# A change to a kernel

A Trainium2 kernel in raw Bass. Each change is traced through the code before it is run; then its result is given, and at the end why.

## The inputs

From the reference program:

~~~python
kernel_name = 'mk_xattn_ffn_d2_seqx_r8_d917f8'
~~~

The reference program's inputs, by name, type and shape:

~~~text
x: float32 [32, 128, 128]
ctx_1024: float32 [32, 77, 128]
mask_SxS2_bk1: bool [128, 77]
mask_BxS2_bf0: bool [32, 77]
L0_xattn_Wq: float32 [128, 128]
L0_xattn_bq: float32 [128]
L0_xattn_Wk: float32 [128, 128]
L0_xattn_bk: float32 [128]
L0_xattn_Wv: float32 [128, 128]
L0_xattn_bv: float32 [128]
L0_xattn_Wo: float32 [128, 128]
L0_xattn_bo: float32 [128]
L0_ffn_Wg: float32 [8, 128]
L0_ffn_W1: float32 [8, 128, 512]
L0_ffn_W2: float32 [8, 512, 128]
L1_xattn_q_w: float32 [128, 128]
L1_xattn_q_b: float32 [128]
L1_xattn_k_w: float32 [128, 128]
L1_xattn_k_b: float32 [128]
L1_xattn_v_w: float32 [128, 128]
L1_xattn_v_b: float32 [128]
L1_xattn_o_w: float32 [128, 128]
L1_xattn_o_b: float32 [128]
L1_ffn_gate_w: float32 [8, 128]
L1_ffn_gate_b: float32 [8]
L1_ffn_w1: float32 [8, 128, 176]
L1_ffn_b1: float32 [8, 176]
L1_ffn_w3: float32 [8, 128, 176]
L1_ffn_b3: float32 [8, 176]
L1_ffn_w2: float32 [8, 176, 128]
L1_ffn_b2: float32 [8, 128]
L1_ffn_sw1: float32 [128, 176]
L1_ffn_sb1: float32 [176]
L1_ffn_sw3: float32 [128, 176]
L1_ffn_sb3: float32 [176]
L1_ffn_sw2: float32 [176, 128]
L1_ffn_sb2: float32 [128]
~~~

## The kernel

This version passes the check below. Parts that the changes do not touch are left out, as marked.

~~~python
from contextlib import ExitStack
import numpy as np
import concourse.bass as bass
from concourse import mybir
F32 = mybir.dt.float32
BF16 = mybir.dt.bfloat16
U8 = mybir.dt.uint8
U32 = mybir.dt.uint32
ALU = mybir.AluOpType
ACT = mybir.ActivationFunctionType
AX = mybir.AxisListType
B, T, D = 32, 128, 128
TK = 77
H, DH = 16, 8
G, J = 4, 4
SCALE = DH ** -0.5
WINDOW = 64
EPS = 1e-5
NP = B // 2
GK = J * TK
VC = DH + 1
VW = H * VC
VN = 128
VM = H * (VW + VC)
MASKED = -1e30
E0, F0 = 8, 512
E1, F1 = 8, 176
E = E0
N = B * T
NB = (E1 + 1) * 2 * F1
NBP = 96
SLOTS = 2 * N // 128 + E
PAST = SLOTS - 2 * N // 128
REGION = N + 128
SHARED = E * REGION + PAST * 128
RW = 132
C_ID, C_HM, C_GM, C_BAND, C_COS, C_SIN = 0, 128, 132, 136, 216, 344
C_HALF, C_EPS, C_BEFORE, C_BACK, C_SLOT, C_FIRST, C_E = 472, 476, 480, 608, 616, 688, 696
C_END = 704
# ... lines 40 to 61 left out
    def __init__(self, sem):
        self.sem, self.base, self.n = sem, 0, 0
    def turn(self, done=None):
        if done is None:
            self.base, self.n = self.base + self.n, 0
        else:
            self.entry, self.per_turn = self.base + self.n, self.n
            self.base, self.n = self.entry + done * self.per_turn, 0
    def leave(self, count):
        assert self.n == self.per_turn
        self.base, self.n = self.entry + count * self.per_turn, 0
    def mark(self, ins):
        self.n += 1
        ins.then_inc(self.sem, 1)
    def wait(self, eng):
        eng.wait_ge(self.sem, self.base + self.n)
    def then(self, eng, ins):
        self.mark(ins)
        self.wait(eng)
def attention(nc, st, layer, w):
    rope = layer == 1
    copies = 3 if rope else 2
    with ExitStack() as ctx:
        def sb(name, shape, dt=F32):
            return ctx.enter_context(nc.sbuf_tensor(f"{name}_{layer}", shape, dt))
        def pb(name, shape, dt=F32):
            return ctx.enter_context(nc.psum_tensor(f"{name}_{layer}", shape, dt))
        def sem(name):
            return ctx.enter_context(nc.semaphore(f"{name}_{layer}"))
# ... lines 91 to 93 left out
        W = sb("W", [128, len(names), 128])
# ... lines 95 to 114 left out
        both = sb("both", [128, 2, E], BF16)
# ... lines 116 to 165 left out
        S = pb("S", [128, G, 512])
# ... lines 167 to 171 left out
        Qp, Qrp = M1[:, 256:512], M1[:, 0:256]
        Kp, Krp = S[:, 0, GK:GK + 2 * TK], S[:, 1, GK:GK + 2 * TK]
        Vp = [S[0:TK, 2, GK:GK + 128], S[0:TK, 3, GK:GK + 128]]
        consts_in = sem("consts_in")
        ctx_in = sem("ctx_in")
        vm_set = sem("vm_set")
        masks_set = sem("masks_set")
        counts_ready = sem("counts_ready")
        mv_ready = sem("mv_ready")
        rstd_ready = sem("rstd_ready")
        xn_ready = sem("xn_ready")
        xT_ready = sem("xT_ready")
        xT_copied = sem("xT_copied")
        q_ready = sem("q_ready")
        qexp_ready = sem("qexp_ready")
        kv_ready = sem("kv_ready")
        k_copied = sem("k_copied")
        v_copied = sem("v_copied")
        kexp_ready = sem("kexp_ready")
        vm_ready = sem("vm_ready")
        s_ready = sem("s_ready")
        sub_done = sem("sub_done")
        exp_done = sem("exp_done")
        pt_ready = sem("pt_ready")
        pt_copied = sem("pt_copied")
        pv_done = sem("pv_done")
        norm_done = sem("norm_done")
        anT_ready = sem("anT_ready")
        aT_copied = sem("aT_copied")
        y_ready = sem("y_ready")
        bo_added = sem("bo_added")
        res_done = sem("res_done")
        dve_step = sem("dve_step")
        pool_step = sem("pool_step")
        mv_set = sem("mv_set")
        idx_set = sem("idx_set")
        xr_ready = sem("xr_ready")
        spread_done = sem("spread_done")
        lg_ready = sem("lg_ready")
        lg_read = sem("lg_read")
        shift_ready = sem("shift_ready")
        prob_ready = sem("prob_ready")
        both_ready = sem("both_ready")
        rank_ready = sem("rank_ready")
        rank_copied = sem("rank_copied")
        pos_ready = sem("pos_ready")
        scattered = sem("scattered")
        filled = sem("filled")
        if rope:
            shared_out = sem("shared_out")
            results_in = sem("results_in")
            weighted = sem("weighted")
            x_taken = sem("x_taken")
        maps_done = sem("maps_done")
        n_const = 16 * (5 if rope else 4 + 4)
        rows = w["rows"]
        FULL = 3
        def turns(body, eng, steps=None):
            for i in range(FULL + 1):
                if steps:
                    steps.turn()
                body(i)
            with eng.Fori(FULL + 1, NP - 2) as i:
                if steps:
                    steps.turn(i - (FULL + 1))
                body(i)
            if steps:
                steps.leave(NP - 2 - (FULL + 1))
            for i in range(NP - 2, NP + 3):
                if steps:
                    steps.turn()
                body(i)
        def live(p):
            return not isinstance(p, int) or 0 <= p < NP
        def wait(eng, s, value):
            if not isinstance(value, int) or value > 0:
                eng.wait_ge(s, value)
        def fill_up(eng, experts):
            eng.wait_ge(st["maps_ready"], layer + 1)
            for e in experts:
                count = 128 * (1 if e < E - 1 else 1 + PAST)
                first = nc.s_assert_within(eng.value_load(st["fill"][0:1, e:e + 1]), 0, (e + 1) * REGION - 128,
                                           skip_runtime_bounds_check_because="a region has room for all the tokens")
                eng.dma_start(rows[bass.ds(first, count), :], st["filling"][e * 128:e * 128 + count, :]).then_inc(filled, 16)
        block = ctx.enter_context(nc.Block())
        @block.sync
        def _(sp):
            def load_ctx(j):
                wait(sp, kv_ready, j)
                sp.dma_start(ctxT[:, :], st["ctxT_dram"][:, bass.ds(j * (2 * TK), 2 * TK)]).then_inc(ctx_in, 16)
            def load_results(j):
                wait(sp, weighted, j)
                for k in range(2):
                    sp.dma_start(yc[:, k, :, :], w["results"][k * N:(k + 1) * N, :].rearrange("(b p) d -> p b d", p=128)
                                 [:, bass.ds(2 * j, 2), :]).then_inc(results_in, 16)
            def store_shared(p):
                sp.wait_ge(spread_done, p + 1)
                sp.wait_ge(idx_set, p + 1)
                sp.dma_start(rows[bass.ds(p * 256 + SHARED, 256), :].rearrange("(s p) d -> p s d", p=128),
                             out_rows[:, :, 2, :]).then_inc(shared_out, 16)
            sp.dma_start(W[:, :, :], w["W"]).then_inc(consts_in, 16)
            sp.dma_start(cols[:, :], w["cols"]).then_inc(consts_in, 16)
            sp.dma_start(bo[:, :], w["bo"].partition_broadcast(128)).then_inc(consts_in, 16)
            sp.dma_start(bv[:, :], w["bv"].partition_broadcast(128)).then_inc(consts_in, 16)
            load_ctx(0)
            if rope:
                sp.dma_start(gb[:, :], w["gb"].partition_broadcast(128)).then_inc(consts_in, 16)
                load_results(0)
                load_results(1)
            else:
                sp.dma_start(am8[:, :], w["am"]).then_inc(consts_in, 16)
                sp.dma_start(amT8[:, :], w["amT"]).then_inc(consts_in, 16)
                sp.dma_start(pad8[:, :], w["pad"].partition_broadcast(128)).then_inc(consts_in, 16)
                sp.dma_start(padT8[:, :], w["padT"]).then_inc(consts_in, 16)
                for b0, b1 in ((2, 8), (8, B)):
                    sp.dma_start(st["x"][:, b0:b1, :], st["x_dram"][:, b0:b1, :]).then_inc(st["x_in"], 16)
            load_ctx(1)
            for dst, src in w["prefetch"]:
                sp.dma_start(dst, src).then_inc(st["weights_in"], 16)
            if not rope:
                sp.wait_ge(st["bias_split"], 1)
                sp.dma_start(st["parts_dram"].rearrange("k (p n) -> p k n", p=NBP), st["bias_parts"][:, :, :])\
                    .then_inc(st["bias_out"], 16)
                sp.wait_ge(st["bias_out"], 16)
                sp.dma_start(st["parts"][:, :], st["parts_dram"]).then_inc(st["bias_in"], 16)
            def turn(i):
                if live(i) and live(i + 2):
                    if rope:
                        load_results(i + 2)
                    load_ctx(i + 2)
                if rope and live(i - 3):
                    store_shared(i - 3)
            turns(turn, sp)
            if rope:
                sp.wait_ge(shared_out, 16 * NP)
            fill_up(sp, range(E - 1, E // 2 - 1, -1))
            sp.wait_ge(scattered, 64 * NP)
            sp.wait_ge(filled, 16 * E)
        @block.gpsimd
        def _(pool):
            steps = Steps(pool_step)
            steps.then(pool, nc.gpsimd.memset(vm[:, :, :], 0.0))
            for s in range(2):
                last = nc.gpsimd.memset(vm[:, s, 0:H * (VW + VC)].rearrange("k (h c) -> k h c", h=H)[:, :, DH:VC], 1.0)
            last.then_inc(vm_set, 1)
            pool.wait_ge(vm_set, 1)
            nc.gpsimd.memset(mv[:, :, :], 1.0).then_inc(mv_set, 1)
            pool.wait_ge(mv_set, 1)
            nc.gpsimd.memset(out_rows[:, :, :, :], 0.0).then_inc(mv_set, 1)
            nc.gpsimd.memset(onesb[:, :], 1.0).then_inc(mv_set, 1)
            pool.wait_ge(consts_in, n_const)
            pool.wait_ge(st["consts_in"], st["n_consts"])
            if rope:
                for s in range(2):
                    last = nc.gpsimd.tensor_copy(bias_qk[:, s, :], cst[:, C_BAND:C_BAND + TK])
                last.then_inc(masks_set, 1)
            def norms(i):
                pool.wait_ge(mv_ready, i + 2)
                steps.then(pool, nc.gpsimd.tensor_tensor(vare[:, :], mv[:, :, 1], cst[:, C_EPS:C_EPS + 4], ALU.add))
                nc.gpsimd.tensor_tensor(rstd[:, :], vare[:, :], cst[:, C_HALF:C_HALF + 4], ALU.pow).then_inc(rstd_ready, 1)
            def scatter(p):
                pool.wait_ge(idx_set, p + 1)
                pool.wait_ge(spread_done, p + 1)
                pool.wait_ge(pos_ready, p + 1)
                steps.mark(nc.gpsimd.tensor_tensor(
                    goes[:, :, :], goes[:, :, :],
                    st["onward"][:, 0:2 * copies].rearrange("p (s c) -> p s c", s=2), ALU.add))
                for s in range(2):
                    for k in range(2):
                        nc.gpsimd.indirect_dma_start(rows[:, :], bass.IndirectOffsetOnAxis(posi[:, k, s:s + 1], 0),
                                                     out_rows[:, s, k, :], None).then_inc(scattered, 16)
            def keys(j):
                pool.wait_ge(k_copied, j + 1)
                k2 = kT[:, :].rearrange("p (s k) -> p s k", s=2)
                if rope:
                    kr2 = krT[:, :].rearrange("p (s k) -> p s k", s=2)
                    tab = [cst[:, c:c + TK].unsqueeze(1).broadcast_to([128, 2, TK]) for c in (C_COS, C_SIN)]
                    steps.mark(nc.gpsimd.tensor_tensor(kcos[:, :, :], k2, tab[0], ALU.mult))
                    steps.then(pool, nc.gpsimd.tensor_tensor(ksin[:, :, :], kr2, tab[1], ALU.mult))
                    steps.then(pool, nc.gpsimd.tensor_tensor(kro[:, :, :], kcos[:, :, :], ksin[:, :, :], ALU.add))
                    k2 = kro[:, :, :]
                for s in range(2):
                    n = j * 2 + s
                    wait(pool, s_ready, n - 1)
                    if not rope:
                        pool.wait_ge(masks_set, 1)
                        steps.mark(nc.gpsimd.tensor_tensor(
                            bias_qk[:, s, :], negA[:, :], negP[:, bass.ds(n * TK, TK)], ALU.add))
                    nc.gpsimd.tensor_tensor(
                        kexp[:, s, :, :], k2[:, s, :].unsqueeze(1).broadcast_to([128, J, TK]),
                        cst[:, C_HM:C_HM + J].unsqueeze(2).broadcast_to([128, J, TK]), ALU.mult).then_inc(kexp_ready, 1)
            def index(p):
                wait(pool, scattered, 64 * p)
                if rope:
                    wait(pool, shared_out, 16 * p)
                steps.wait(pool)
                nc.gpsimd.tensor_tensor(out_rows[:, :, :, D:D + 1].bitcast(U32), goes[:, :, :].unsqueeze(3),
                                        st["zero"][:, 0:2 * copies].rearrange("p (s c) -> p s c", s=2).unsqueeze(3),
                                        ALU.add).then_inc(idx_set, 1)
            def padded_values(j, s):
                n = j * 2 + s
                pool.wait_ge(v_copied, j + 1)
                wait(pool, pv_done, n - 1)
                own = vm[:, s, 0:H * (VW + VC)].rearrange("k (h c) -> k h c", h=H)[:, :, 0:DH]
                nc.gpsimd.tensor_tensor(own, vs[:, s, :].rearrange("k (h d) -> k h d", d=DH),
                                        bv[0:TK, :].rearrange("k (h d) -> k h d", d=DH), ALU.add).then_inc(vm_ready, 1)
            def output_bias(j):
                pool.wait_ge(xn_ready, 2 * j + 2)
                xb = x[:, bass.ds(j * 2, 2), :]
                nc.gpsimd.tensor_tensor(xb, xb, bo[:, :].unsqueeze(1).broadcast_to([128, 2, D]), ALU.add).then_inc(bo_added, 1)
            def take_results(j):
                pool.wait_ge(weighted, j + 1)
                steps.then(pool, nc.gpsimd.tensor_tensor(yw[:, 0, :, :], yw[:, 0, :, :], yw[:, 1, :, :], ALU.add))
                xb = x[:, bass.ds(j * 2, 2), :]
                nc.gpsimd.tensor_tensor(xb, xb, yw[:, 0, :, :], ALU.add).then_inc(x_taken, 1)
            steps.then(pool, nc.gpsimd.tensor_copy(goes[:, :, :], st["dest"][:, :, 0:copies]))
            if rope:
                take_results(0)
                take_results(1)
            norms(-1)
            keys(0)
            output_bias(0)
            def turn(i):
                if live(i + 1) or live(i - 2):
                    norms(i)
                if live(i):
                    padded_values(i, 0)
                    padded_values(i, 1)
                if live(i - 3):
                    index(i - 3)
                if live(i + 1):
                    output_bias(i + 1)
                if rope and live(i) and live(i + 2):
                    take_results(i + 2)
                if live(i + 1):
                    keys(i + 1)
                if live(i - 3):
                    scatter(i - 3)
            turns(turn, pool, steps)
        @block.scalar
        def _(act):
            act.wait_ge(consts_in, n_const)
            def x_copy(i):
                act.wait_ge(xT_ready, i + 2)
                first, end = 0 if live(i + 1) else 2 * T, 4 * T if live(i - 2) else 2 * T
                nc.scalar.activation(xT[:, first:end], M1[:, first:end], ACT.Copy).then_inc(xT_copied, 1)
            def kv_copy(j):
                act.wait_ge(kv_ready, j + 1)
                wait(act, vm_ready, 2 * j)
                last = nc.scalar.activation(kT[:, :], Kp, ACT.Identity, bias=bias["k"])
                if rope:
                    last = nc.scalar.activation(krT[:, :], Krp, ACT.Identity, bias=bias["kr"])
                last.then_inc(k_copied, 1)
                for s in range(2):
                    last = nc.scalar.activation(vs[:, s, :], Vp[s], ACT.Copy)
                last.then_inc(v_copied, 1)
            def pt_copy(n, r):
                act.wait_ge(pt_ready, n * G + (r + 1))
                nc.scalar.activation(pT[:, r, :, :], ptp[r % 2][:, :, :], ACT.Copy).then_inc(pt_copied, 1)
            def exps(n, s):
                act.wait_ge(sub_done, n + 1)
                p = pr[:, s, :, :].rearrange("p h k -> p (h k)")
                nc.scalar.activation(p, p, ACT.Exp, scale=SCALE).then_inc(exp_done, 1)
            def at_copy(n):
                act.wait_ge(anT_ready, n + 1)
                nc.scalar.activation(aT[:, :], anTp, ACT.Copy).then_inc(aT_copied, 1)
            def rank_copy(p):
                act.wait_ge(rank_ready, p + 1)
                nc.scalar.activation(rank[:, :, :], rankp.rearrange("p (a e) -> p a e", e=E), ACT.Copy).then_inc(rank_copied, 1)
            def spread(p):
                act.wait_ge(xr_ready, p + 1)
                wait(act, scattered, 64 * p)
                if rope:
                    wait(act, shared_out, 16 * p)
                nc.scalar.activation(out_rows[:, :, :, 0:D], xr[:, :, :].unsqueeze(2).broadcast_to([128, 2, copies, D]),
                                     ACT.Copy).then_inc(spread_done, 1)
            def weigh(j):
                act.wait_ge(results_in, 32 * j + 32)
                wait(act, x_taken, j)
                for k in range(2):
                    for s in range(2):
                        last = nc.scalar.activation(yw[:, k, s, :], yc[:, k, s, :], ACT.Copy,
                                                    scale=st["wsel"][0][:, k, bass.ds(2 * j + s, 1)])
                last.then_inc(weighted, 1)
            def router_exp(p):
                act.wait_ge(shift_ready, p + 1)
                nc.scalar.activation(prob[:, :, :], shift[:, :, :], ACT.Exp).then_inc(prob_ready, 1)
            if rope:
                weigh(0)
                weigh(1)
            x_copy(-1)
            kv_copy(0)
            def turn(i):
                a, b = 2 * i, 2 * i + 1
                if live(i - 1):
                    at_copy(a - 2)
                if live(i - 1):
                    for r in range(G):
                        pt_copy(b - 2, r)
                if live(i):
                    exps(a, 0)
                if live(i - 3):
                    spread(i - 3)
                if rope and live(i) and live(i + 2):
                    weigh(i + 2)
                if live(i - 1):
                    at_copy(b - 2)
                if live(i - 3):
                    rank_copy(i - 3)
                if live(i + 1) or live(i - 2):
                    x_copy(i)
                if live(i):
                    for r in range(3):
                        pt_copy(a, r)
                if rope and live(i - 2):
                    router_exp(i - 2)
                if live(i + 1):
                    kv_copy(i + 1)
                if live(i):
                    pt_copy(a, 3)
                    exps(b, 1)
            turns(turn, act)
            if not rope:
                act.wait_ge(shift_ready, 1)
                nc.scalar.activation(top[:, 1, :], top[:, 0, :], ACT.Exp).then_inc(prob_ready, 1)
            fill_up(act, range(E // 2))
        @block.vector
        def _(dve):
            steps = Steps(dve_step)
            dve.wait_ge(consts_in, n_const)
            dve.wait_ge(st["consts_in"], st["n_consts"])
            if not rope:
                nc.vector.tensor_scalar(negA[:, :], am8[:, :], MASKED, None, ALU.mult)
                nc.vector.tensor_scalar(negP[:, :], pad8[:, :], MASKED, None, ALU.mult).then_inc(masks_set, 1)
                nc.vector.tensor_scalar(keepA[:, :], amT8[:, :], -1.0, 1.0, ALU.mult, ALU.add)
                nc.vector.tensor_scalar(keepP[:, :], padT8[:, :], -1.0, 1.0, ALU.mult, ALU.add).then_inc(masks_set, 1)
                dve.wait_ge(counts_ready, 1)
                steps.then(dve, nc.vector.tensor_scalar(some[:, :], Y[:, 0:B], 1.0, None, ALU.min))
                steps.then(dve, nc.vector.reciprocal(isome[:, :], some[:, :]))
                steps.then(dve, nc.vector.tensor_tensor(nz[:, :], some[:, :], isome[:, :], ALU.mult))
            def row(n):
                return x[:, bass.ds(n, 1), :].rearrange("p a d -> p (a d)")
            def norm_stats(p, at):
                for s in range(2):
                    last = nc.vector.bn_stats(stats[:, at + s, :], row(p * 2 + s))
                steps.mark(last)
            def norm_mean(at):
                for s in range(2):
                    last = nc.vector.bn_aggr(mv[:, at + s, :], stats[:, at + s, :])
                return last
            def norm_x(j):
                dve.wait_ge(rstd_ready, j + 1)
                for s in range(2):
                    nc.vector.tensor_scalar(xn[:, s, :], row(j * 2 + s), mv[:, s, 0:1], rstd[:, s:s + 1],
                                            ALU.subtract, ALU.mult).then_inc(xn_ready, 1)
            def router_x(p):
                dve.wait_ge(rstd_ready, p + 4)
                wait(dve, spread_done, p)
                wait(dve, xT_ready, p + 3)
                for s in range(2):
                    last = nc.vector.tensor_scalar(xr[:, s, :], row(p * 2 + s), mv[:, 2 + s, 0:1], rstd[:, 2 + s:3 + s],
                                                   ALU.subtract, ALU.mult)
                last.then_inc(xr_ready, 1)
            V = nc.vector
            back = cst[:, C_BACK:C_BACK + E]
            def over_e(a):
                return a.unsqueeze(2).broadcast_to([128, 2, E])
            def over_s(a):
                return a.unsqueeze(1).broadcast_to([128, 2, E])
            def do(ins):
                steps.then(dve, ins)
            def take_logits(p):
                dve.wait_ge(lg_ready, p + 1)
                logits = lgp.rearrange("p (s e) -> p s e", s=2)
                if rope:
                    V.tensor_copy(lg[:, :, :], logits).then_inc(lg_read, 1)
                    dve.wait_ge(lg_read, p + 1)
                    do(V.tensor_reduce(best[:, :], lg[:, :, :], AX.X, ALU.max))
                    V.tensor_tensor(shift[:, :, :], lg[:, :, :], over_e(best[:, :]), ALU.subtract).then_inc(shift_ready, 1)
                else:
                    V.tensor_scalar(key[:, :, :], logits, -1e38, None, ALU.max).then_inc(lg_read, 1)
            def softmax_logits(p):
                dve.wait_ge(prob_ready, p + 1)
                do(V.tensor_reduce(total[:, :], prob[:, :, :], AX.X, ALU.add))
                do(V.reciprocal(rtotal[:, :], total[:, :]))
                do(V.tensor_tensor(prob[:, :, :], prob[:, :, :], over_e(rtotal[:, :]), ALU.mult))
                do(V.tensor_tensor(key[:, :, :], prob[:, :, :], over_s(gb[:, :]), ALU.add))
                steps.mark(V.tensor_scalar(key[:, :, :], key[:, :, :], -1e38, None, ALU.max))
            def choose(p):
                if not rope:
                    dve.wait_ge(lg_read, p + 1)
# ... lines 563 to 579 left out
            def place(p):
                dve.wait_ge(rank_copied, p + 1)
                steps.mark(V.tensor_tensor(pos[:, :, :], rank[:, 0:2, :], over_s(carry[:, 0, :]), ALU.add))
                do(V.tensor_tensor(carry[:, 1, :], carry[:, 0, :], rank[:, 2, :], ALU.add))
                steps.mark(V.tensor_tensor(carry[:, 0, :], carry[:, 1, :], rank[:, 3, :], ALU.add))
                do(V.tensor_tensor(posk[:, :, :, :], oh[:, :, :, :], pos[:, :, :].unsqueeze(1).broadcast_to([128, 2, 2, E]),
                                   ALU.mult))
                do(V.tensor_reduce(posf[:, :, :], posk[:, :, :, :], AX.X, ALU.add))
                V.tensor_copy(posi[:, :, :], posf[:, :, :]).then_inc(pos_ready, 1)
# ... lines 589 to 609 left out
            def softmax_shift(n, s):
                dve.wait_ge(s_ready, n + 1)
                sc = S[:, :, 0:GK].rearrange("p g (j k) -> p g j k", k=TK)
                steps.then(dve, nc.vector.tensor_reduce(
                    mx[:, :].rearrange("p (g j) -> p g j", g=G), sc, AX.X, ALU.max))
                wait(dve, pv_done, n - 1)
                nc.vector.tensor_tensor(
                    pr[:, s, :, :].rearrange("p (g j) k -> p g j k", g=G), sc,
                    mx[:, :].rearrange("p (g j) -> p g j", g=G).unsqueeze(3).broadcast_to([128, G, J, TK]),
                    ALU.subtract).then_inc(sub_done, 1)
            def normalise(n, s):
                heads = O.rearrange("p (h c) -> p h c", h=H)
                dve.wait_ge(pv_done, n + 1)
                steps.then(dve, nc.vector.reciprocal(rden[:, :], heads[:, :, DH]))
                nc.vector.scalar_tensor_tensor(
                    an[:, s, :].rearrange("p (h d) -> p h d", d=DH), heads[:, :, 0:DH],
                    1.0 if rope else nz[:, bass.ds(n, 1)], rden[:, :].unsqueeze(2).broadcast_to([128, H, DH]),
                    ALU.mult, ALU.mult).then_inc(norm_done, 1)
            def residual(n, pair):
                dve.wait_ge(y_ready, n + 1)
                dve.wait_ge(bo_added, pair + 1)
                xb = x[:, bass.ds(n, 1), :].rearrange("p a d -> p (a d)")
                nc.vector.tensor_tensor(xb, xb, Y, ALU.add).then_inc(res_done, 1)
# ... lines 633 to 653 left out
            def turn(i):
                a, b = 2 * i, 2 * i + 1
                if live(i + 1):
                    if rope:
                        dve.wait_ge(x_taken, i + 2)
                    norm_stats(i + 1, 0)
                if live(i - 2):
                    dve.wait_ge(res_done, 2 * i - 2)
                    norm_stats(i - 2, 2)
                if live(i):
                    softmax_shift(a, 0)
                else:
                    steps.wait(dve)
                last = None
                if live(i + 1):
                    last = norm_mean(0)
                if live(i - 2):
                    last = norm_mean(2)
                if last:
                    last.then_inc(mv_ready, 1)
                if live(i - 3):
                    choose(i - 3)
                if live(i + 1):
                    norm_x(i + 1)
                if live(i - 2):
                    router_x(i - 2)
                if live(i - 1):
                    residual(a - 2, i - 1)
                    normalise(b - 2, 1)
                if live(i):
                    softmax_shift(b, 1)
                if live(i - 1):
                    residual(b - 2, i - 1)
                if live(i - 2):
                    take_logits(i - 2)
                if live(i - 3):
                    place(i - 3)
                if live(i + 1):
                    q_expand(i + 1)
                if live(i):
                    normalise(a, 0)
                if rope and live(i - 2):
                    softmax_logits(i - 2)
            turns(turn, dve, steps)
# ... lines 698 to 717 left out
            def by_slot(a):
                return a.unsqueeze(2).broadcast_to([128, SLOTS, E])
            def by_expert(a):
                return a.unsqueeze(1).broadcast_to([128, SLOTS, E])
# ... lines 722 to 736 left out
        def _(pe):
            pe.wait_ge(consts_in, n_const)
            pe.wait_ge(st["consts_in"], st["n_consts"])
            if not rope:
                pe.wait_ge(masks_set, 2)
# ... lines 742 to 776 left out
            def router_logits(p):
                pe.wait_ge(xT_copied, p + 4)
                for s in range(2):
                    last = nc.tensor.matmul(lgp[:, s * E:(s + 1) * E], xT[:, (2 + s) * T:(3 + s) * T], st["Wg"][layer][:, :],
                                            start=True, stop=True)
                last.then_inc(lg_ready, 1)
            def ranks(p, i):
                pe.wait_ge(both_ready, p + 1)
                pe.wait_ge(norm_done, 2 * i if live(i - 1) else B)
                pe.wait_ge(aT_copied, 2 * i - 1 if live(i - 1) else B)
                wait(pe, rank_copied, p)
                nc.tensor.matmul(rankp[:, 0:2 * E], beforeb[:, :], both[:, :, :], start=True, stop=False)
                nc.tensor.matmul(rankp[:, E:2 * E], onesb[:, :], both[:, 0, :], start=False, stop=True)
                nc.tensor.matmul(rankp[:, 2 * E:4 * E], onesb[:, :], both[:, :, :], start=True, stop=True).then_inc(rank_ready, 1)
            def scores(n, s, i):
                pe.wait_ge(qexp_ready, i + 1)
                pe.wait_ge(kexp_ready, n + 1)
                wait(pe, sub_done, n)
                if s == 0:
                    pe.wait_ge(v_copied, i + 1)
                for g in range(G):
                    out = S[:, g, 0:GK]
                    nc.tensor.matmul(out, qexp[:, s, g, :], kexp[:, s, :, :], start=True, stop=False)
                    last = nc.tensor.matmul(out, identb[:, :], bias_qk[:, s, :].unsqueeze(1).broadcast_to([128, J, TK]),
                                            start=False, stop=True)
                last.then_inc(s_ready, 1)
            def transpose_group(n, s, r):
                wait(pe, pt_copied, n * G + (r - 1))
                for j in range(J):
                    last = nc.tensor.transpose(ptp[r % 2][:, j, :], pr[:, s, r * J + j, :], ident)
                last.then_inc(pt_ready, 1)
            def value_group(n, s, r, i):
                if r == 0:
                    wait(pe, aT_copied, n)
                    if not s and live(i - 3):
                        pe.wait_ge(rank_copied, i - 2)
                pe.wait_ge(pt_copied, n * G + (r + 1))
# ... lines 814 to 835 left out
            def transpose_out(n, s):
                pe.wait_ge(norm_done, n + 1)
                nc.tensor.transpose(anTp, an[:, s, :], ident).then_inc(anT_ready, 1)
            def project_out(n, s, i):
                pe.wait_ge(aT_copied, n + 1)
                wait(pe, res_done, n)
                if s and (live(i + 1) or live(i - 2)):
                    pe.wait_ge(xT_copied, i + 2)
                elif not s:
                    wait(pe, qexp_ready, i + 1 if live(i) else NP)
                nc.tensor.matmul(Y, aT[:, :], wt["o"], start=True, stop=True).then_inc(y_ready, 1)
# ... lines 847 to 849 left out
            def turn(i):
                a, b = 2 * i, 2 * i + 1
                if live(i):
                    scores(a, 0, i)
                if live(i - 1):
                    transpose_out(a - 2, 0)
                    values(b - 2, 1, i, first=lambda: project_out(a - 2, 0, i))
                if live(i):
                    scores(b, 1, i)
                if live(i - 3):
                    ranks(i - 3, i)
                if live(i - 1):
                    transpose_out(b - 2, 1)
                if live(i + 1) or live(i - 2):
                    front_x(i)
                def last_products():
                    if live(i - 2):
                        router_logits(i - 2)
                    if live(i - 1):
                        project_out(b - 2, 1, i)
                if live(i):
                    values(a, 0, i, between=(lambda: front_qkv(i + 1)) if live(i + 1) else None, first=last_products)
                else:
                    last_products()
            turns(turn, pe)
def experts(nc, st, layer, w):
    two = layer == 1
    U = 4
    F = F1 if two else F0
    FC = 2 if two else 4
    UW = 2 * F if two else F
    NSH = B if two else 0
    NS = NSH + SLOTS
    NT = NS // U
    CH = B // U
    with ExitStack() as ctx:
        def sb(name, shape, dt=F32):
            return ctx.enter_context(nc.sbuf_tensor(f"{name}_e{layer}", shape, dt))
        def pb(name):
            return ctx.enter_context(nc.psum_tensor(f"{name}_e{layer}", [128, 4, 128], F32))
        def sem(name):
            return ctx.enter_context(nc.semaphore(f"{name}_e{layer}"))
# ... lines 892 to 912 left out
        hT_ready, hT_copied = sem("hT_ready"), sem("hT_copied")
        yp_ready, ys_ready = sem("yp_ready"), sem("ys_ready")
        ys_out = [sem(f"ys_out{s}") for s in range(U)]
        if two:
# ... lines 917 to 923 left out
        def wait(eng, s, value):
            if not isinstance(value, int) or value > 0:
                eng.wait_ge(s, value)
        def row(t, n):
            return t[:, bass.ds(n, 1), :].rearrange("p a d -> p (a d)")
        EDGE = SLOTS // U
        def turns(body, eng, steps=None):
            def loop(start, end, routed):
                with eng.Fori(start, end) as i:
                    if steps:
                        steps.turn(i - start)
                    body(i, routed)
                if steps:
                    steps.leave(end - start)
            def peeled(i):
                if steps:
                    steps.turn()
                body(i, None)
            peeled(0)
            peeled(1)
            if two:
                loop(2, EDGE - 1, True)
                peeled(EDGE - 1)
                peeled(EDGE)
                peeled(EDGE + 1)
                loop(EDGE + 2, NT - 1, False)
            else:
                loop(2, NT - 1, True)
            peeled(NT - 1)
            peeled(NT)
        def live(n):
            return not isinstance(n, int) or 0 <= n < NS
        def chunk(i, routed):
            if not two or routed or (routed is None and not EDGE < i <= EDGE + CH):
                return None
            return i - (EDGE + 1)
        def ready_slots(c):
            return c * U + (SLOTS + U)
        def is_routed(n, routed):
            return n < SLOTS if routed is None else routed
        def expert(eng, n, routed):
            if not is_routed(n, routed):
                return E
            return nc.s_assert_within(eng.value_load(emap[0:1, bass.ds(n, 1)]), 0, E - 1,
                                      skip_runtime_bounds_check_because="VectorE bounds the map's entries by E - 1")
        def reuse(i):
            return 16 * i
        block = ctx.enter_context(nc.Block())
        @block.sync
        def _(sp):
            def load(n, s, routed):
                if n is not s:
                    wait(sp, xsT_ready, n - (U - 1))
                    if is_routed(n - U if isinstance(n, int) else n, routed):
                        wait(sp, xi_copied, n - (U - 1))
                if is_routed(n, routed):
                    r = nc.s_assert_within(sp.value_load(rowmap[0:1, bass.ds(n, 1)]), 0, SHARED - 128,
                                           skip_runtime_bounds_check_because="the map's rows are those of its experts' tiles")
                else:
                    r = n * 128 + (SHARED - SLOTS * 128)
                sp.dma_start(xs[:, s, :], rows[bass.ds(r, 128), :]).then_inc(xs_in[s], 16)
            for s in range(U):
                load(s, s, None)
            def load_results(c):
                if isinstance(c, int) and c == 0:
                    for s in range(U):
                        sp.wait_ge(ys_out[s], 16 * SLOTS // U)
                wait(sp, results_in, 32 * c)
                for k in range(2):
                    sp.dma_start(yg[:, k, bass.ds(c * U, U), :], results[k * N:(k + 1) * N, :].rearrange("(b p) d -> p b d", p=128)
                                 [:, bass.ds(c * U, U), :]).then_inc(results_in, 16)
            def store(c):
                sp.wait_ge(x_done, c + 1)
                sp.dma_start(st["out_dram"][:, bass.ds(c * U, U), :], x[:, bass.ds(c * U, U), :]).then_inc(st["x_out"], 16)
            def turn(i, routed):
                c = chunk(i, routed)
                if c is not None:
                    if isinstance(c, int) and c == 0:
                        load_results(0)
                    if not isinstance(c, int) or c + 1 < CH:
                        load_results(c + 1)
                for s in range(U):
                    if live(U * i + s + U):
                        load(U * i + U + s, s, routed)
                if c is not None and not (isinstance(c, int) and c == 0):
                    store(c - 1)
            turns(turn, sp)
            if two:
                store(CH - 1)
                sp.wait_ge(st["x_out"], 16 * CH)
            else:
                for s in range(U):
                    sp.wait_ge(ys_out[s], 16 * SLOTS // U)
        @block.gpsimd
        def _(pool):
            if two:
                nc.gpsimd.memset(h[:, :, :], 0.0).then_inc(h_set, 1)
                pool.wait_ge(h_set, 1)
                nc.gpsimd.memset(h[:, :, F:F + 1], 1.0).then_inc(h_set, 1)
            def send(s):
                nc.gpsimd.indirect_dma_start(results[:, :], bass.IndirectOffsetOnAxis(xi[:, s:s + 1], 0), ys[:, s, :], None)\
                    .then_inc(ys_out[s], 16)
            def note(n, s, i, results_of):
                wait(pool, ys_out[s], reuse(i))
                pool.wait_ge(xs_in[s], 16 * i + 16)
                if results_of is not None:
                    pool.wait_ge(ys_ready, results_of + 1)
                    pool.wait_ge(xi_copied, results_of + 1)
                nc.gpsimd.tensor_tensor(xi[:, s:s + 1], xs[:, s, D:D + 1].bitcast(U32), st["zero"][:, 0:1], ALU.add).then_inc(xi_copied, 1)
            def take_results(c):
                pool.wait_ge(weighted, c + 1)
                y = [yg[:, k, bass.ds(c * U, U), :] for k in range(2)]
                nc.gpsimd.tensor_tensor(y[0], y[0], y[1], ALU.add).then_inc(summed, 1)
                pool.wait_ge(summed, c + 1)
                pool.wait_ge(ys_ready, ready_slots(c))
                xb = x[:, bass.ds(c * U, U), :]
                nc.gpsimd.tensor_tensor(xb, xb, y[0], ALU.add).then_inc(x_done, 1)
            def turn(i, routed):
                for s in range(U):
                    n = U * i + s
                    sends = live(n - 3) and is_routed(n - 3, routed)
                    if live(n - 1) and is_routed(n - 1, routed):
                        note(n - 1, (s - 1) % U, i - (s < 1), n - 3 if sends else None)
                    elif sends:
                        pool.wait_ge(ys_ready, n - 2)
                        pool.wait_ge(xi_copied, n - 2)
                    if sends:
                        send((s - 3) % U)
                c = chunk(i, routed)
                if c is not None:
                    take_results(c)
            turns(turn, pool)
        @block.scalar
        def _(act):
            act.wait_ge(st["weights_in"], st["n_weights"])
            if two:
                act.wait_ge(h_set, 2)
            def x_copy(n, s):
                act.wait_ge(xsT_ready, n + 1)
                nc.scalar.activation(xsT[:, s % 2, :], xTp[:, 0, :], ACT.Copy).then_inc(xsT_copied, 1)
            def silu(n, s):
                if two:
                    act.wait_ge(hb_ready, n + 1)
                    nc.scalar.activation(h[:, s % 2, 0:F], hm[:, s % 2, :], ACT.Silu).then_inc(h_ready, 1)
                else:
                    act.wait_ge(up_ready, n + 1)
                    nc.scalar.activation(h[:, s % 2, :], up[s % 2][:, :], ACT.Silu).then_inc(h_ready, 1)
            def h_copy(n, s):
                act.wait_ge(hT_ready, n + 1)
                nc.scalar.activation(hT[:, s % 2, :, :], hTp[s % 2][:, 0:FC, :], ACT.Copy).then_inc(hT_copied, 1)
            def weigh(c, t):
                if t == 0:
                    act.wait_ge(results_in, 32 * c + 32)
                for k in range(2):
                    y = yg[:, k, bass.ds(c * U + t, 1), :].rearrange("p a d -> p (a d)")
                    last = nc.scalar.activation(y, y, ACT.Copy, scale=st["wsel"][1][:, k, bass.ds(c * U + t, 1)])
                if t == U - 1:
                    last.then_inc(weighted, 1)
            x_copy(0, 0)
            def turn(i, routed):
                c = chunk(i, routed)
                for s in range(U):
                    n = U * i + s
                    if live(n + 1):
                        x_copy(n + 1, s + 1)
                    if two and live(n - 1):
                        h_copy(n - 1, s + 1)
                    if live(n):
                        silu(n, s)
                    if c is not None:
                        weigh(c, s)
            turns(turn, act)
        @block.vector
        def _(dve):
            steps = Steps(dve_step)
            V = nc.vector
            def hidden(n, s):
                dve.wait_ge(up_ready, n + 1)
                steps.then(dve, V.tensor_copy(hb[:, s % 2, :], up[s % 2][:, 0:F]))
                V.tensor_tensor(hm[:, s % 2, :], hb[:, s % 2, :], up[s % 2][:, F:UW], ALU.mult).then_inc(hb_ready, 1)
            def h_copy(n, s):
                dve.wait_ge(hT_ready, n + 1)
                V.tensor_copy(hT[:, s % 2, :, :], hTp[s % 2][:, 0:FC, :]).then_inc(hT_copied, 1)
            def y_copy(n, s, i, routed):
                if routed:
                    wait(dve, ys_out[s], reuse(i))
                dve.wait_ge(yp_ready, n + 1)
                if routed:
                    V.tensor_copy(ys[:, s, :], yp[s % 2]).then_inc(ys_ready, 1)
                else:
                    xb = row(x, n - SLOTS)
                    V.tensor_tensor(xb, xb, yp[s % 2], ALU.add).then_inc(ys_ready, 1)
            def turn(i, routed):
                for s in range(U):
                    n = U * i + s
                    if two:
                        if live(n):
                            hidden(n, s)
                    elif live(n - 1):
                        h_copy(n - 1, s + 1)
                    if live(n - 2):
                        y_copy(n - 2, (s - 2) % U, i - (s < 2), is_routed(n - 2, routed))
            turns(turn, dve, steps)
        @block.tensor
        def _(pe):
            pe.wait_ge(st["weights_in"], st["n_weights"])
            pe.wait_ge(st["bias_in"], 16)
            def take(n, s, i):
                pe.wait_ge(xs_in[s], 16 * i + 16)
                nc.tensor.transpose(xTp[:, 0, :], xs[:, s, 0:D], ident).then_inc(xsT_ready, 1)
            def widen(n, s, e):
                pe.wait_ge(xsT_copied, n + 1)
                last = nc.tensor.matmul(up[s % 2][:, 0:UW], xsT[:, s % 2, :], row(W1, e), start=True, stop=not two)
                if two:
                    last = nc.tensor.matmul(up[s % 2][:, 0:UW], three[:, :], row(w["B1"], e), start=False, stop=True)
                last.then_inc(up_ready, 1)
            def turn_hidden(n, s):
                pe.wait_ge(h_ready, n + 1)
                for c in range(FC):
                    last = nc.tensor.transpose(hTp[s % 2][:, c, :], h[:, s % 2, c * 128:(c + 1) * 128], ident)
                last.then_inc(hT_ready, 1)
            def narrow(n, s, e):
                pe.wait_ge(hT_copied, n + 1)
                wait(pe, ys_ready, n - 1)
                w2 = W2[:, bass.ds(e, 1), :, :].rearrange("p a c d -> p (a c) d")
                for c in range(FC):
                    last = nc.tensor.matmul(yp[s % 2], hT[:, s % 2, c, :], w2[:, c, :], start=(c == 0),
                                            stop=(c == FC - 1))
                last.then_inc(yp_ready, 1)
            take(0, 0, 0)
            def turn(i, routed):
                of = {0: expert(pe, U * i, routed)} if live(U * i) else {}
                for s in range(U):
                    n = U * i + s
                    if live(n):
                        widen(n, s, of[s])
                    if live(n + 1):
                        take(n + 1, (s + 1) % U, i + (s == U - 1))
                    if live(n - 1):
                        turn_hidden(n - 1, s + 1)
                    if s < 2 and live(n - 2):
                        of[s - 2] = expert(pe, n - 2, routed)
                    if s + 1 < U and live(n + 1):
                        of[s + 1] = expert(pe, n + 1, routed)
                    if live(n - 2):
                        narrow(n - 2, s, of[s - 2])
            turns(turn, pe)
def build(nc, dram, phases=4):
    with ExitStack() as ctx:
        def sb(name, shape, dt=F32):
            return ctx.enter_context(nc.sbuf_tensor(name, shape, dt))
        I32 = mybir.dt.int32
        st = {"x": sb("x_res", [128, B, D]), "cst": sb("cst", [128, C_END]), "identb": sb("identb", [128, 128], BF16),
              "wsel": [sb(f"wsel{l}", [128, 2, B]) for l in range(2)], "Wg": [sb(f"Wg{l}", [128, E]) for l in range(2)],
              "dest": sb("dest", [128, 2, 4], U32), "fill": sb("fill", [128, E], I32),
              "tiles": sb("tiles", [128, 4, E]), "tiles_u": sb("tiles_u", [128, 2, E], U32), "one": sb("one", [128, E]), "zero": sb("zero", [128, E], U32),
              "onward": sb("onward", [128, E], U32),
              "big": sb("big", [128, 2, SLOTS, E]), "slot_f": sb("slot_f", [128, 2, SLOTS]),
              "emap": sb("emap", [128, SLOTS], I32), "rowmap": sb("rowmap", [128, SLOTS], I32)}
        st["filling"] = dram["filling"]
        st["ctxT_dram"], st["n_consts"], st["n_weights"] = dram["ctxT"], 16 * 5 + 4, 16 * 4
        parts = sb("parts", [3, NB], BF16)
        st["parts"], st["parts_dram"] = parts, nc.dram_tensor("bias_parts", (3, NB), BF16, kind="Internal").ap()
        st["bias"], st["bias_parts"], st["bias_rest"] = (sb("bias", [NBP, NB // NBP]), sb("bias_p", [NBP, 3, NB // NBP], BF16),
                                                         sb("bias_r", [NBP, 2, NB // NBP]))
        st["three"] = sb("three", [3, 128], BF16)
        w0 = {"W1": sb("W1_0", [128, E, F0]), "W2": sb("W2_0", [128, E, F0 // 128, D])}
        w1 = {"W1": sb("W1_1", [128, E + 1, 2 * F1]), "W2": sb("W2_1", [128, E + 1, 2, D]),
              "B1": parts[:, :].rearrange("k (e f) -> k e f", e=E + 1)}
        prefetch = [(t[:], dram[f"e0_{k}"]) for k, t in w0.items()]
        prefetch += [(w1[k][:], dram[f"e1_{k}"]) for k in ("W1", "W2")]
        for name in ("consts_in", "x_in", "ident_ready", "weights_in", "maps_ready", "x_out", "bias_split", "bias_out", "bias_in"):
            st[name] = ctx.enter_context(nc.semaphore(f"{name}_all"))
        rows = [nc.dram_tensor(f"rows{l}", (SHARED + l * N, RW), F32, kind="Internal").ap() for l in range(2)]
        results = [nc.dram_tensor(f"results{l}", (2 * N + (E + PAST) * 128, D), F32, kind="Internal").ap() for l in range(2)]
        st["x_dram"] = dram["x"].rearrange("b t d -> t b d")
        st["out_dram"] = dram["out"].rearrange("b t d -> t b d")
        with nc.Block() as block:
            @block.sync
            def _(sp):
                sp.dma_start(st["cst"][:, :], dram["cst"]).then_inc(st["consts_in"], 16)
                sp.dma_start(st["x"][:, 0:2, :], st["x_dram"][:, 0:2, :]).then_inc(st["x_in"], 16)
                for l in range(2):
                    sp.dma_start(st["Wg"][l][:, :], dram[f"e{l}_Wg"]).then_inc(st["consts_in"], 16)
                sp.dma_start(st["bias"][:, :], dram["e1_B"]).then_inc(st["consts_in"], 16)
                sp.dma_start(st["dest"][:, :, :], dram["dest"]).then_inc(st["consts_in"], 16)
            @block.gpsimd
            def _(pool):
                nc.gpsimd.memset(st["one"][:, :], 1.0).then_inc(st["consts_in"], 1)
                nc.gpsimd.memset(st["three"][:, :], 1.0).then_inc(st["consts_in"], 1)
                nc.gpsimd.memset(st["zero"][:, :], 0).then_inc(st["consts_in"], 1)
                nc.gpsimd.memset(st["onward"][:, :], 2 * T).then_inc(st["consts_in"], 1)
            @block.vector
            def _(dve):
                dve.wait_ge(st["consts_in"], st["n_consts"])
                nc.vector.tensor_copy(st["identb"][:, :], st["cst"][:, C_ID:C_ID + 128]).then_inc(st["ident_ready"], 1)
        names = ("W", "cols", "bo", "bv")
        if phases >= 1:
            attention(nc, st, 0, {**{k: dram[f"a0_{k}"] for k in names + ("am", "amT", "pad", "padT")},
                                  "rows": rows[0], "prefetch": prefetch})
        if phases >= 2:
            experts(nc, st, 0, {**w0, "rows": rows[0], "results": results[0]})
        if phases >= 3:
            attention(nc, st, 1, {**{k: dram[f"a1_{k}"] for k in names}, "gb": dram["e1_gb"], "rows": rows[1],
                                  "results": results[0], "prefetch": []})
        if phases >= 4:
            experts(nc, st, 1, {**w1, "rows": rows[1], "results": results[1]})
        else:
            with nc.Block() as block:
                @block.sync
                def _(sp):
                    sp.dma_start(st["out_dram"], st["x"][:, :, :]).then_inc(st["x_out"], 16)
                    sp.wait_ge(st["x_out"], 16)
def layout(v):
    a = {k: np.asarray(t) for k, t in v.items()}
    swap = np.arange(D).reshape(H, 2, DH // 2)[:, ::-1].reshape(D)
    out = {"x": a["x"], "cst": shape_constants()}
    out["dest"] = (np.arange(4)[None, None] * N + np.arange(2)[None, :, None] * T + np.arange(T)[:, None, None]).astype(np.uint32)
    out["filling"] = np.zeros(((E + PAST) * 128, RW), np.uint32)
    out["filling"][:, D] = 2 * N + np.arange((E + PAST) * 128)
    out["filling"] = out["filling"].view(np.float32)
    out["ctxT"] = a["ctx_1024"].transpose(2, 0, 1).reshape(D, B * TK)
    q = "L0_xattn_"
    out["a0_W"] = np.stack([a[q + n].T for n in ("Wq", "Wk", "Wv", "Wo")], 1)
# ... lines 1248 to 1267 left out
def kernel(**inputs):
    import concourse.bacc as bacc
    from concourse.bass_utils import run_bass_kernel_spmd
    nc = bacc.Bacc("TRN2", target_bir_lowering=False, num_devices=1)
    arrays = layout(inputs)
    dram = {k: nc.dram_tensor(f"in_{k}", t.shape, mybir.dt.from_np(t.dtype), kind="ExternalInput").ap()
            for k, t in arrays.items()}
    dram["out"] = nc.dram_tensor("out_x", (B, T, D), F32, kind="ExternalOutput").ap()
    build(nc, dram)
    r = run_bass_kernel_spmd(nc, [{f"in_{k}": t for k, t in arrays.items()}], core_ids=[0])
    return r.results[0]["out_x"]
~~~

## The check

Each version is built for the chip and then run in the instruction-level simulator with its race detector on. The run must end, and the outputs must be finite and agree with the reference within bounds. A version can fail by a data race, a semaphore race, a deadlock, NaN or inf, wrong values, a read of memory that it has not written, or a refusal by the build. The simulator fills memory that was never written with NaN and refuses most reads of bytes that still belong to an earlier tile.

## Change 1, to the kernel above

~~~diff
--- before.py
+++ after.py
@@ -269,6 +269,8 @@
                 sp.wait_ge(idx_set, p + 1)
                 sp.dma_start(rows[bass.ds(p * 256 + SHARED, 256), :].rearrange("(s p) d -> p s d", p=128),
                              out_rows[:, :, 2, :]).then_inc(shared_out, 16)
+            if rope:
+                load_results(0)
             sp.dma_start(W[:, :, :], w["W"]).then_inc(consts_in, 16)
             sp.dma_start(cols[:, :], w["cols"]).then_inc(consts_in, 16)
             sp.dma_start(bo[:, :], w["bo"].partition_broadcast(128)).then_inc(consts_in, 16)
@@ -276,7 +278,6 @@
             load_ctx(0)
             if rope:
                 sp.dma_start(gb[:, :], w["gb"].partition_broadcast(128)).then_inc(consts_in, 16)
-                load_results(0)
                 load_results(1)
             else:
                 sp.dma_start(am8[:, :], w["am"]).then_inc(consts_in, 16)
@@ -410,7 +411,6 @@
             turns(turn, pool, steps)
         @block.scalar
         def _(act):
-            act.wait_ge(consts_in, n_const)
             def x_copy(i):
                 act.wait_ge(xT_ready, i + 2)
                 first, end = 0 if live(i + 1) else 2 * T, 4 * T if live(i - 2) else 2 * T
@@ -459,6 +459,7 @@
             if rope:
                 weigh(0)
                 weigh(1)
+            act.wait_ge(consts_in, n_const)
             x_copy(-1)
             kv_copy(0)
             def turn(i):
@@ -1144,7 +1145,8 @@
                 last.then_inc(hT_ready, 1)
             def narrow(n, s, e):
                 pe.wait_ge(hT_copied, n + 1)
-                wait(pe, ys_ready, n - 1)
+                if isinstance(n, int) and n == NS - 1:
+                    pe.wait_ge(ys_ready, n - 1)
                 w2 = W2[:, bass.ds(e, 1), :, :].rearrange("p a c d -> p (a c) d")
                 for c in range(FC):
                     last = nc.tensor.matmul(yp[s % 2], hT[:, s % 2, c, :], w2[:, c, :], start=(c == 0),
~~~

### Trace

1. The hunks.
- Hunks 1 and 2 (attention, SP, `rope` only): `load_results(0)` moves from after the `gb` load to the head of the queue. It touches `yc`, DRAM `results[0]` and `results_in`.
- Hunks 3 and 4 (attention, ACT): `act.wait_ge(consts_in, n_const)` moves below `weigh(0)` and `weigh(1)`. It touches `yc`, `yw`, `wsel[0]`, `weighted` and `x_taken`.
- Hunk 5 (experts, PE): `wait(pe, ys_ready, n - 1)` in `narrow` stays only for `n == NS - 1`. It touches PSUM `yp[s % 2]`, in both layers.

2. Is `results[0]` complete when SP reads it first? The writers are the indirect DMAs of `send`, each `.then_inc(ys_out[s], 16)`. SP ends the layer 0 experts with `sp.wait_ge(ys_out[s], 16 * SLOTS // U)`, with SLOTS = 64 + 8 = 72, so 288 per slot, or 18 sends of 16. The Trainium skill's DMA page says the full count means that the data has landed. SP itself made that wait, so the early read finds finished bytes.

3. Can the new SP order stall? `load_results(0)` calls `wait(sp, weighted, 0)`, which emits no wait. Then come W, cols, bo, bv, ctx 0 and gb: five increments of 16 on `consts_in`, equal to `n_const` = 80. `load_results(1)` waits `weighted` >= 1. ACT's `weigh(0)` waits only `results_in` >= 32, from the two DMAs already issued. `weigh(1)` waits `results_in` >= 64 and `x_taken` >= 1. Pool's `take_results(0)` supplies the latter after its own `consts_in` wait, whose five DMAs precede `load_results(1)`. No cycle exists.

4. Does `weigh` need a constant of this block? It reads `yc`, covered by `results_in`, and `st["wsel"][0]`, filled before this attention block. `yw` is protected by `x_taken`. `bias["k"]` is first used in `kv_copy(0)`, below the moved wait. In layer 0 no weighing runs, so the wait still precedes `x_copy(-1)`. A second group cannot feed the first wait early either: `load_results(1)` is issued only after `weighted` reaches 1.

5. What orders `narrow(n)` after `y_copy(n-2)`, the last reader of the same `yp`, in layer 0? DVE step m runs `h_copy(m-1)` and then `y_copy(m-2)`. `h_copy(n)` is at step n+1, behind `y_copy(n-2)` at step n. For n = 10, `hT_copied` >= 11 comes from step 11, while `y_copy(8)` ran in step 10. The Trainium skill's PSUM page calls the VectorE queue strict FIFO, so the remaining `pe.wait_ge(hT_copied, n + 1)` carries the order.

6. In layer 1 `h_copy` is on ACT, so that argument does not transfer. Does `hT_copied` alone suffice? `h_copy(n)` follows `silu(n)`, which waits `hb_ready` n+1 from `hidden(n)`. DVE step n runs `hidden(n)` before `y_copy(n-2)`, so this reaches only `y_copy(n-3)`: not enough.

7. PE has another wait first. PE step n+2 issues `turn_hidden(n+1)` before `narrow(n)`, and it waits `h_ready` >= n+2. That comes from `silu(n+1)`, which waits `hb_ready` >= n+2 from `hidden(n+1)`. DVE runs that in step n+1, after `y_copy(n-2)` of step n.
- First trip: `narrow(2)` in step 4 follows `turn_hidden(3)`, hence `hidden(3)`, hence `y_copy(0)`.
- Middle: `narrow(50)` follows `turn_hidden(51)` and `hidden(51)`, behind `y_copy(48)`. Loop registers keep the same order, and across a turn edge s = 0 still has `turn_hidden` before `narrow`.
- Near the end, NS = 32 + 72 = 104: `narrow(102)` is preceded by `turn_hidden(103)` and thus by `y_copy(100)`.

8. The end: for `narrow(103)`, `live(104)` is false and no `turn_hidden` helps. It runs in `peeled(26)`, s = 1: n - 2 = 103, a Python int, so the kept branch emits `ys_ready` >= 103, meaning `y_copy(101)` is done. In layer 0 the same branch fires at 71. The boundary is exact.

9. Did the removed wait guard more? `hT` reuse runs through `hT_ready`, and `up` reuse through `h_ready`; both are unchanged. Pool's `ys_ready` waits remain, and DVE is the only incrementer. PSUM placement is unchanged, and the ordering against `y_copy(n-2)` is kept.

10. Weighing: every replaced order has a printed chain. The riskiest access is layer 1's matmul into `yp[s % 2]` for n < 103, closed by `pe.wait_ge(h_ready, n + 1)` in `turn_hidden(n+1)`; the kept branch closes n = 103. The forecast is a pass.

Verdict before the run: it passes the check (chance of passing: 94 in 100).

### Result

The version passed the check.

## Why change 1 passed

A near version failed with a data race:

~~~text
PsumBankConflict: PSUM bank conflict (core 0): PE WRITE(yp1_e1) and the earlier DVE READ(yp1_e1) both use PSUM bank 6, partitions 0-31, and nothing orders them: the earlier instruction is DVE instruction #2111 and engine PE is only synchronized with DVE instructions through #2110.
Prior Instruction I-8251 : DVE TensorTensor wait:S[yp_ready_e1]>=102 out=[dt.float32@x_res_set+3712:[[4096, 128], [1, 128]]] in=[dt.float32@x_res_set+3712:[[4096, 128], [1, 128]], dt.float32@yp1_e1_set:[[512, 128], [1, 128]]] op=AluOpType.add  update:S[ys_ready_e1]++1
[cut]
~~~

From that version to this one:

~~~diff
--- before.py
+++ after.py
@@ -270,4 +270,6 @@
                 sp.dma_start(rows[bass.ds(p * 256 + SHARED, 256), :].rearrange("(s p) d -> p s d", p=128),
                              out_rows[:, :, 2, :]).then_inc(shared_out, 16)
+            if rope:
+                load_results(0)
             sp.dma_start(W[:, :, :], w["W"]).then_inc(consts_in, 16)
             sp.dma_start(cols[:, :], w["cols"]).then_inc(consts_in, 16)
@@ -277,5 +279,4 @@
             if rope:
                 sp.dma_start(gb[:, :], w["gb"].partition_broadcast(128)).then_inc(consts_in, 16)
-                load_results(0)
                 load_results(1)
             else:
@@ -411,5 +412,4 @@
         @block.scalar
         def _(act):
-            act.wait_ge(consts_in, n_const)
             def x_copy(i):
                 act.wait_ge(xT_ready, i + 2)
@@ -460,4 +460,5 @@
                 weigh(0)
                 weigh(1)
+            act.wait_ge(consts_in, n_const)
             x_copy(-1)
             kv_copy(0)
@@ -1145,4 +1146,6 @@
             def narrow(n, s, e):
                 pe.wait_ge(hT_copied, n + 1)
+                if isinstance(n, int) and n == NS - 1:
+                    pe.wait_ge(ys_ready, n - 1)
                 w2 = W2[:, bass.ds(e, 1), :, :].rearrange("p a c d -> p (a c) d")
                 for c in range(FC):
~~~

The weakest place is `narrow` in the two-matrix experts block. The matmul of tile n overwrites `yp[s % 2]`, which `y_copy(n-2)` reads. For n up to 102, PE issues `turn_hidden(n+1)` first. Its `pe.wait_ge(h_ready, n + 1)` reaches back through `silu(n+1)` to `hidden(n+1)`, which VectorE runs after `y_copy(n-2)`.

With 104 tiles, tile 103 has no successor: `live(104)` is false. Its `hT_copied` wait reaches back only to `hidden(103)`, which precedes `y_copy(101)` in the same VectorE step. The lines `if isinstance(n, int) and n == NS - 1:` and `pe.wait_ge(ys_ready, n - 1)` then demand 102 increments, the last from `y_copy(101)`. `peeled(NT)` passes a Python int, so the branch is emitted.

The near version lacks exactly these two lines in `narrow`. Its message shows a read of `yp1_e1` waiting for `yp_ready_e1` >= 102, which is `y_copy(101)`, as #2111, with PE synchronized through #2110, likely the multiply of `hidden(103)`. The PE write is likely `narrow(103)`.

The deciding rule is in the Trainium skill's PSUM page: accesses by two engines to one bank and quadrant must be ordered. The chain that orders them is in the code.

On a chip. No chip run of this version is shown, and a pass in the simulator leaves that open.

The trace in hindsight. Steps 7 and 8 decided it: the `turn_hidden(n+1)` chain up to n = 102, and the kept wait at 103. Recounted, 32 + 72 = 104 tiles give NT = 26; `peeled(26)` at s = 1 yields n - 2 = 103, and `pe.wait_ge(ys_ready, n - 1)` with n = 103 asks for `ys_ready` >= 102, the count that `y_copy(101)` completes. Step 6's shortfall of one read matches the near version's #2110 against #2111.

Step 8 is false in one number: it gives the kept wait as `ys_ready` >= 103, but n - 1 is 102 for n = 103. Its conclusion stands, because the 102nd increment is the one from `y_copy(101)`.

In step 4 the claim that `wsel[0]` is filled before the block rests on left-out lines. The pass settles for the checker the doubts about the early `results[0]` read, the moved `consts_in` wait and the startup order of steps 2 to 4.

To carry over. When a per-tile wait guarding reuse of a PSUM buffer is dropped because a later tile's wait implies it, trace that chain separately for each layer's engine assignment, and check the last tile, which has no later tile to supply it.
